# A change to a kernel

A Trainium2 kernel in raw Bass. Each change is traced through the code before it is run; then its result is given, and at the end why.

## The inputs

From the reference program:

~~~python
kernel_name = 'mk_vit_tower_postln_d4_tok_img256_r4_822c09'
~~~

The reference program's inputs, by name, type and shape:

~~~text
x: float32 [16, 3, 96, 96]
L0_tok_W: float32 [64, 768]
L0_tok_b: float32 [64]
L0_attn_ln_w: float32 [64]
L0_attn_ln_b: float32 [64]
L0_attn_Wu: float32 [64, 128]
L0_attn_bu: float32 [128]
L0_attn_Wv: float32 [64, 128]
L0_attn_bv: float32 [128]
L0_attn_Wbase: float32 [64, 128]
L0_attn_bbase: float32 [128]
L0_attn_q_w: float32 [1, 128]
L0_attn_q_b: float32 [1, 128]
L0_attn_k_w: float32 [1, 128]
L0_attn_k_b: float32 [1, 128]
L0_attn_w_rel: float32 [2047]
L0_attn_Wo: float32 [128, 64]
L0_attn_bo: float32 [64]
L0_ffn_gate_w: float32 [64, 8]
L0_ffn_gate_b: float32 [8]
L0_ffn_w1: float32 [8, 64, 256]
L0_ffn_b1: float32 [8, 256]
L0_ffn_w2: float32 [8, 256, 64]
L0_ffn_b2: float32 [8, 64]
L1_attn_nu_log: float32 [64]
L1_attn_theta_log: float32 [64]
L1_attn_gamma_log: float32 [64]
L1_attn_B_re: float32 [64, 64]
L1_attn_B_im: float32 [64, 64]
L1_attn_C_re: float32 [64, 64]
L1_attn_C_im: float32 [64, 64]
L1_ffn_router_w: float32 [8, 64]
L1_ffn_w1: float32 [8, 64, 64]
L1_ffn_b1: float32 [8, 64]
L1_ffn_w2: float32 [8, 64, 64]
L1_ffn_b2: float32 [8, 64]
L2_attn_Wq: float32 [64, 64]
L2_attn_Wk: float32 [64, 64]
L2_attn_Wv: float32 [64, 64]
L2_attn_Wo: float32 [64, 64]
L2_ffn_gamma: float32 [64]
L2_ffn_beta: float32 [64]
L2_ffn_Wr: float32 [64, 8]
L2_ffn_br: float32 [8]
L2_ffn_W1: float32 [8, 64, 128]
L2_ffn_b1: float32 [8, 128]
L2_ffn_W2: float32 [8, 128, 64]
L2_ffn_b2: float32 [8, 64]
L3_attn_W: float32 [64, 64]
L3_ffn_W1: float32 [64, 256]
L3_ffn_b1: float32 [256]
L3_ffn_Wg: float32 [256, 8]
L3_ffn_bg: float32 [8]
L3_ffn_Wd: float32 [8, 256, 64]
L3_ffn_bd: float32 [8, 64]
~~~

## The kernel

This version passes the check below. Parts that the changes do not touch are left out, as marked.

~~~python
from contextlib import ExitStack
import numpy as np
import concourse.bass as bass
from concourse import mybir
ALU = mybir.AluOpType
ACT = mybir.ActivationFunctionType
AX = mybir.AxisListType.X
F32 = mybir.dt.float32
BF16 = mybir.dt.bfloat16
I32 = mybir.dt.int32
P = 128
IMAGES, SIDE, PATCH, CHANNELS = 16, 96, 16, 3
POS = (SIDE // PATCH) ** 2
TOK = IMAGES * POS
D = 64
HALF = TOK // 2
TT, NT = 96, HALF // 96
PER = IMAGES // 2
IN_K = CHANNELS * PATCH * PATCH // P
E = 8
CAP = -(-5 * TOK // (4 * E))
MPE = 1024
HEADS, DH, TOP = 4, 16, 8
SPAD = 40
QT = 5
FT = 5
NEG = -1.0e30
EPS = 1e-5
FMAX = 3.4028234e38
PI = float(np.pi)
WIDTHS = [
# ... lines 32 to 45 left out
OFF = {}
# ... lines 47 to 50 left out
WCOLS = _at
GROUPS = {"tok": ("tok_w", "gamma_log"), "a0": ("bu", "bo_row"), "f0": ("gate_w", "w1_0"), "f0b": ("w2_0", "w2_0"),
          "cen": ("lru_c1", "b2_2"), "r1": ("lru_b1", "w1_1"), "r2": ("wq2", "w1_2"), "r3": ("W3", "Wd")}
CONST_WIDTHS = [("ident", P), ("ident2", P), ("centre", P), ("mean", 2), ("rope_c", POS), ("rope_s", POS), ("sign", 1),
                ("first", E)]
COFF = {}
# ... lines 57 to 60 left out
CCOLS = _at
BCONST_WIDTHS = [("ones_tri", 2 * TT), ("ident", P), ("id2", D), ("selk", QT * P)]
BOFF = {}
# ... lines 64 to 67 left out
BCOLS = _at
SEL1, SEL2 = 2 * E * P, E * P
SEMS = """tok_w const bconst sels maskk patch0 patch1 patch2 patch3 patch4 patch5
# ... lines 71 to 84 left out
def tower(nc, patches, weights, consts, bconsts, sels, maskk, bias3, scratch, out):
    with ExitStack() as ctx:
        def sb(name, shape, dt=F32):
            return ctx.enter_context(nc.sbuf_tensor(name, shape, dt))
        S = {n: ctx.enter_context(nc.semaphore(n)) for n in SEMS}
        X = sb("patch_sb", [P, IN_K, TOK])
        WT = sb("weights_sb", [P, WCOLS])
        CT = sb("consts_sb", [P, CCOLS])
        BT = sb("bconsts_sb", [P, BCOLS], BF16)
        SL = sb("selectors", [P, SEL1 + SEL2], BF16)
        def w(name, rows=P, r0=0):
            a, b = OFF[name]
            return WT[r0:r0 + rows, a:b]
        def c(name, rows=P, r0=0):
            a, b = COFF[name]
            return CT[r0:r0 + rows, a:b]
        def cb(name, rows=P, r0=0):
            a, b = BOFF[name]
            return BT[r0:r0 + rows, a:b]
        HP = sb("h", [P, HALF])
        XN = sb("xn", [P, HALF])
        XC = sb("centred", [P, HALF])
        SQ = sb("squares", [P, HALF])
        SD = sb("std", [P, 4 * NT])
        WRG, BRC = sb("router2_gamma", [P, 2 * E]), sb("router2_bias", [TT, E])
        RS = sb("rstd", [TT, 4 * NT])
        eps = sb("eps", [P, 2])
        ones = sb("ones", [P, HALF])
        csum = sb("row_sums", [P, 32])
        U, B1, B2 = (sb(n, [P, TOK]) for n in ("u_sb", "base_sb", "base_sw_sb"))
        V = sb("v_sb", [P, 8, P])
        QP, QS, KP, KS = (sb(n, [P, TOK]) for n in ("qp", "qs", "kp", "ks"))
        QF, KF = sb("q_rot", [P, TOK]), sb("k_rot", [P, TOK])
        ST, KT = sb("s_biased", [P, 8, POS]), sb("kernel_T", [P, 8, POS])
        UC = sb("u_ctx", [P, TOK])
# ... lines 120 to 127 left out
        CTF = sb("combine_parts_T32", [P, HALF])
        idle_in = sb("idle_operand", [P, 512], BF16)
        RING, GRING = 8, 4
        HR = sb("hidden", [P, RING, 2, HALF])
        HG = sb("hidden_gated", [P, GRING, 2, HALF])
        RY = sb("guard_y", [P, HALF])
# ... lines 134 to 140 left out
        rr = sb("decay", [P, TOK])
        ua, ub = sb("lru_ua", [P, TOK]), sb("lru_ub", [P, TOK])
        wst = sb("lru_state", [P, TOK])
        WC, WS = sb("lru_wc", [P, TOK]), sb("lru_ws", [P, TOK])
        QA = sb("q_parts12", [P, QT * P], BF16)
        QB = sb("q_part3_sel", [P, QT * P], BF16)
        q2b = sb("q2_tmp", [D, QT * P], BF16)
        qres = sb("q_rest", [P, QT * P])
        KB = sb("k_parts_img", [P, POS * D], BF16)
        k1f = sb("k_rest", [TT, NT * P])
        kp3 = sb("k_parts_tok", [TT, 3, NT * P], BF16)
        SC = sb("scores", [P, QT, HEADS, SPAD])
        REP = sb("scores_rest", [P, QT, HEADS, SPAD])
        PR = sb("probs", [P, QT, HEADS, 64])
        top = sb("top8", [P, QT, HEADS, 8])
        X1 = X[:, :, :].rearrange("p k t -> p (k t)")
        SE = X1[:, 0:QT * HEADS * SPAD].rearrange("p (j h s) -> p j h s", j=QT, h=HEADS)
        TE = X1[:, QT * HEADS * SPAD:QT * HEADS * (SPAD + 8)].rearrange("p (j h s) -> p j h s", j=QT, h=HEADS)
        d20 = [sb(f"row_stat{i}", [P, QT * HEADS]) for i in range(2)]
        PT = sb("probs_T", [P, 2, QT * P])
        VB = sb("v_blockdiag", [P, 2, IMAGES, 2 * DH])
        CX = sb("ctx2_sb", [P, HALF])
        XT = sb("x3_T", [P, HALF])
        E3 = sb("exp3_sb", [P, 8, POS])
        S3 = sb("s3_sb", [P, 8, POS])
        r3 = [sb(f"row3_{i}", [P, 8]) for i in range(3)]
        ET = sb("probs3_T", [POS, 8, P])
        HB = sb("h_by_image", [POS, PER, P])
        HH = HR[:, 0:2, :, :].rearrange("p c h n -> p c (h n)")
        BR = sb("bias3_rows", [65, E * D])
        BT3, BR3 = sb("bias3_bf", [65, E * D], BF16), sb("bias3_rest", [65, E * D])
        BD3 = sb("bias3_parts", [65, E * D], BF16)
        one3 = sb("ones_bf", [65, P], BF16)
        YM = X[:, :, :].rearrange("p k t -> p (k t)")[:, 0:FT * (E + 1) * D].rearrange("p (i d e) -> p i d e", e=E + 1, d=D)
        LT = sb("logits3_T", [P, P + 64])
        R = sb("residual", [P, FT, D])
        R2, ss = sb("residual_sq", [P, FT, D]), sb("square_sums", [P, FT])
        O = sb("out_sb", [P, FT, D])
        warm = sb("table_warm", [1, 32])
        PS = ctx.enter_context(nc.psum_tensor("ps", [P, 8, 512], F32))
        ZA, ZB, G, YB, MB = 0, 2, 4, 6, 7
        def two(bank, rows=P, r0=0):
            return PS[r0:r0 + rows, bank:bank + 2, 0:HALF]
        def flat2(bank, n, rows=P):
            return PS[0:rows, bank:bank + 2, :].rearrange("p b f -> p (b f)")[:, 0:n]
        def halves(ap):
            return ap.rearrange("p (h n) -> p h n", h=2)
# ... lines 188 to 194 left out
        def cols(t):
            return slice(t * TT, (t + 1) * TT)
        def rows(h):
            return slice(h * 64, h * 64 + 64)
        def img(b):
            return (b % 2) * 64, b // 2
        FFN = {0: (2 * E, lambda ch: ch // 2), 1: (E // 2, lambda ch: ch), 2: (E, lambda ch: ch)}
        BASE = {0: 0, 1: 2 * E, 2: 2 * E + E // 2}
        GBASE = {0: 0, 1: E, 2: E + E // 2}
        CHUNKS = 2 * E + E // 2 + E
        GATE_AT = {0: [G] * 2 * E, 1: [G, ZA, ZB, G], 2: [G, G, ZA, ZB, G, ZA, ZB, G]}
        block = ctx.enter_context(nc.Block())
        @block.sync
        def _(sp):
            def load(group, sem):
                a, b = OFF[GROUPS[group][0]][0], OFF[GROUPS[group][1]][1]
                sp.dma_start(WT[:, a:b], weights[:, a:b]).then_inc(S[sem], 16)
# ... lines 212 to 235 left out
            for q in range(FT):
                if q < FT - 1:
                    sp.wait_ge(S["out_act"], q + 1)
                else:
                    sp.wait_ge(S["out_dve"], 1)
                if q == 0:
                    for h in range(2):
                        sp.dma_start(out[h * HALF + 2 * P:(h + 1) * HALF, :], O[32 * h:32 * h + 32, 0, :])\
                            .then_inc(S["stored"], 16)
                else:
                    at = ((q - 1) // 2) * HALF + ((q - 1) % 2) * P
                    sp.dma_start(out[at:at + P, :], O[:, q, :]).then_inc(S["stored"], 16)
            sp.wait_ge(S["stored"], 6 * 16)
        @block.gpsimd
        def _(pool):
            steps = [0]
            def link(ins):
                steps[0] += 1
                ins.then_inc(S["pool_step"], 1)
                pool.wait_ge(S["pool_step"], steps[0])
            def gates32(n):
                pool.wait_ge(S["comb_t"], n + 1)
                pool.tensor_copy(CTF[0:6 * E, :], CT3[0:6 * E, :]).then_inc(S["ctf_ready"], 1)
            fills = [(eps[:, 0:1], EPS), (eps[:, 1:2], EPS * EPS), (ones[:, :], 1.0), (SC[:, :, :, :], NEG), (PR[:, :, :, SPAD:64], 0.0), (VB[:, :, :, :], 0.0),
                     (warm[:, :], 0.0), (rr[:, :], 1.0),
                     (ss[:, :], 1.0)]
            for n, (t, value) in enumerate(fills):
                pool.memset(t, value).then_inc(S["filled"], 1)
            pool.wait_ge(S["filled"], len(fills))
            pool.wait_ge(S["lru_exp"], 2)
            link(pool.tensor_scalar(par[:, 4:5], par[:, 2:3], 1.0 / (2 * PI), None, ALU.mult))
            link(pool.tensor_copy(kint[:, :], par[:, 4:5]))
            link(pool.tensor_copy(par[:, 7:8], kint[:, :]))
            hi = float(np.float32(6.28125))
            link(pool.tensor_scalar(par[:, 4:5], par[:, 7:8], -hi, par[:, 2:3], ALU.mult, ALU.add))
            link(pool.tensor_scalar(par[:, 4:5], par[:, 7:8], -(2 * PI - hi), par[:, 4:5], ALU.mult, ALU.add))
            pool.tensor_scalar(par[:, 4:5], par[:, 4:5], 3.1415925, -3.1415925, ALU.min, ALU.max)\
                .then_inc(S["lru_ang"], 1)
            link(pool.memset(ck[:, 0:1], 1.0))
            link(pool.memset(sk[:, 0:1], 0.0))
            link(pool.memset(rr[:, 0:TOK:POS], 0.0))
            gates32(0)
            pool.wait_ge(S["lru_sin"], 2)
            link(pool.tensor_scalar(rr[:, :], rr[:, :], par[:, 1:2], None, ALU.mult))
# ... lines 280 to 283 left out
            while known < POS - 1:
# ... lines 285 to 290 left out
                link(pool.tensor_scalar(ck[:, new], cj, cz, None, ALU.mult))
                link(pool.tensor_scalar(sk[:, new], cj, sz, None, ALU.mult))
                link(pool.tensor_tensor(ck[:, new], ck[:, new], tt1[:, 0:n], ALU.subtract))
                link(pool.tensor_tensor(sk[:, new], sk[:, new], tt2[:, 0:n], ALU.add))
                known += n
            pool.tensor_scalar(Cin[:, :], ck[:, :], par[:, 3:4], None, ALU.mult).then_inc(S["lru_tab"], 1)
            pool.tensor_scalar(Sin[:, :], sk[:, :], par[:, 3:4], c("sign"), ALU.mult, ALU.mult).then_inc(S["lru_tab"], 1)
            pool.tensor_scalar(Cout[:, :], ck[:, :], c("sign"), None, ALU.mult).then_inc(S["lru_tab"], 1)
            pool.tensor_scalar(Sout[:, :], sk[:, :], -1.0, None, ALU.mult).then_inc(S["lru_tab"], 1)
            pool.wait_ge(S["bconst"], 16)
            pool.tensor_copy(KB[0:64, :].rearrange("p (s e) -> p s e", s=POS),
                             cb("id2", 64).unsqueeze(1).to_broadcast([64, POS, D])).then_inc(S["idrep"], 1)
            pool.wait_ge(S["idrep"], 1)
            pool.tensor_copy(QB[64:120, :], cb("selk", 56, 64)).then_inc(S["idrep"], 1)
            pool.wait_ge(S["idrep"], 2)
            gates32(1)
            pool.wait_ge(S["w_r2"], 16)
            pool.tensor_scalar(WRG[:, :], w("Wr"), w("gam2"), None, ALU.mult).then_inc(S["wr_gam"], 1)
            cut = ((0, 3), (3, QT))
            pool.wait_ge(S["topped"], QT * HEADS)
            for a, b in cut:
                pool.tensor_tensor(SE[:, a:b, :, :].rearrange("p j h s -> p (j h) s"),
                                   SC[:, a:b, :, :].rearrange("p j h s -> p (j h) s"),
                                   top[:, a:b, :, 0].rearrange("p j h -> p (j h)").unsqueeze(2)
                                   .to_broadcast([P, (b - a) * HEADS, SPAD]), ALU.subtract).then_inc(S["sub2"], 1)
            pool.wait_ge(S["top_sum"], 1)
            for n, (a, b) in enumerate(cut):
                pool.wait_ge(S["exp2_out"], n + 1)
                pool.tensor_tensor(SE[:, a:b, :, :].rearrange("p j h s -> p (j h) s"),
                                   SE[:, a:b, :, :].rearrange("p j h s -> p (j h) s"),
                                   d20[1][:, a * HEADS:b * HEADS].unsqueeze(2).to_broadcast([P, (b - a) * HEADS, SPAD]),
                                   ALU.mult).then_inc(S["norm2"], 1)
            gates32(2)
            pool.wait_ge(S["bias3_c"], 1)
            link(pool.tensor_copy(BD3[0:1, :], BR[0:1, :]))
            for r in (32, 64):
                link(pool.tensor_copy(BT3[r:r + 1, :], BR[r:r + 1, :]))
            link(pool.tensor_tensor(BD3[32:33, :], BR[32:33, :], BT3[32:33, :], ALU.subtract))
            link(pool.tensor_tensor(BR3[64:65, :], BR[64:65, :], BT3[64:65, :], ALU.subtract))
            link(pool.tensor_copy(BT3[64:65, :], BR3[64:65, :]))
            pool.tensor_tensor(BD3[64:65, :], BR3[64:65, :], BT3[64:65, :], ALU.subtract).then_inc(S["bias3_split"], 1)
        @block.tensor
        def _(pe):
            mm = pe.matmul
            def idle(n, bank):
                for _ in range(n):
                    mm(PS[:, bank, :], idle_in[:, 0:P], idle_in[:, :], start=True, stop=True)
            def variance(k):
                idle(2, ZA)
                pe.wait_ge(S["sq"], k + 1)
                for t in range(NT):
                    last = mm(psVar[:, 2 * t:2 * t + 2], SQ[:, cols(t)], c("mean"), start=True, stop=True)
                last.then_inc(S["var"], 1)
            def broadcast(dst, at):
                for t in range(NT):
                    for h in range(2):
                        last = mm(dst[rows(h), cols(t)], RS[:, at + 2 * t + h:at + 2 * t + h + 1].to_broadcast([TT, D]),
                                  c("ident", TT)[:, 0:TT], start=True, stop=True)
                last.then_inc(S["bc"], 1)
            def spread(k):
                bank = MB if k == 4 else ZA
                idle(1 if k in (1, 3, 4) else 3, bank)
                pe.wait_ge(S["rs"], k + 1)
                broadcast(psBC, 0)
                idle(2, bank)
            def residual(name, stop=False):
                mm(psY, c(name), HP[:, :], start=True, stop=stop, skip_group_check=True)
            def logits(n, src, weight):
                for t in range(NT):
                    last = mm(PS[0:TT, MB, 2 * E * t:2 * E * (t + 1)], src[:, cols(t)], weight, start=True, stop=True)
                last.then_inc(S["logits"], 1)
            def ffn(n, src):
                chunks, gate_of = FFN[n]
                w1 = w(f"w1_{n}").rearrange("p (c f) -> p c f", f=P)
                w2 = w(f"w2_{n}").rearrange("p (c d) -> p c d", d=D)
                sel = (SL[:, 0:SEL1] if n != 1 else SL[:, SEL1:SEL1 + SEL2]).rearrange("p (g h f) -> p g h f", h=2, f=P)
                def up(ch):
                    z = ZA if ch % 2 == 0 else ZB
                    if ch >= 2:
                        pe.wait_ge(S["act_out"], BASE[n] + ch - 1)
                    for h in range(2):
                        last = mm(PS[:, z + h, 0:HALF], w1[rows(h), ch, :], src[rows(h), :], start=True, stop=True)
                    last.then_inc(S["z_done"], 1)
                def gate(g, bank, after=None):
                    if after is not None:
                        pe.wait_ge(S["gated"], BASE[n] + after + 1)
                    for h in range(2):
                        last = mm(PS[:, bank + h, 0:HALF], sel[:, g, h, :], CT3[:, :], start=True, stop=True)
                    last.then_inc(S["gates"], 1)
                def down(ch):
                    pe.wait_ge(S["gated"], BASE[n] + ch + 1)
                    for h in range(2):
                        last = mm(PS[rows(h), YB, 0:HALF], w2[:, ch, :], HG[:, ch % GRING, h, :],
                                  start=False, stop=(ch == chunks - 1), skip_group_check=True)
                    last.then_inc(S["y_done"], 1)
                def bias2(start):
                    pe.wait_ge(S["ctf_ready"], n + 1)
                    if n == 2:
                        pe.wait_ge(S["hp"], 6)
                    mm(psY, w(f"b2_{n}"), CTF[:, :], start=start, stop=False, skip_group_check=True)
# ... lines 391 to 549 left out
            pe.wait_ge(S["cen_c"], 1)
            residual("ident")
            idle(9, MB)
            for which, (name, src) in enumerate((("lru_c1", WC), ("lru_c2", WS))):
                pe.wait_ge(S["lru_w"], which + 1)
                for h in range(2):
# ... lines 556 to 572 left out
            for h in range(2):
                last = mm(PS[:, ZB + h, 0:HALF], w("wq2")[rows(h), :],
                          HP[rows(h), :].rearrange("p (b n) -> p n b", n=POS), start=True, stop=True)
            last.then_inc(S["q_done"], 1)
# ... lines 577 to 582 left out
            last.then_inc(S["v2_done"], 1)
            residual("ident")
            mm(PS[0:TT, MB, 0:E], w("bet2", 64).to_broadcast([64, TT]), w("Wr", 64)[:, 0:E], start=True, stop=True)\
                .then_inc(S["wr_bet_mm"], 1)
            idle(8, ZA + 1)
# ... lines 588 to 594 left out
            for j in range(QT):
                for g in range(j + 1):
                    keys = min(8, POS - 8 * g)
                    if n >= 4:
                        pe.wait_ge(S["score_red"], n - 3)
                    k2 = 120 if g == j else 112
                    mm(PS[:, n % 4, 0:keys * D].rearrange("p (s e) -> p s e", e=D), QA[:, j * P:(j + 1) * P],
                       cb("id2").unsqueeze(1).to_broadcast([P, keys, D]), start=True, stop=False)
                    mm(PS[:, n % 4, 0:keys * D], QB[0:k2, j * P:(j + 1) * P],
                       KB[0:k2, g * 8 * D:(g * 8 + keys) * D], start=False, stop=True).then_inc(S["score_mm"], 1)
                    n += 1
            pe.wait_ge(S["score_red"], n)
            idle(7, MB)
            pe.wait_ge(S["topped"], QT * HEADS)
            idle(7, MB)
            pe.wait_ge(S["top_sum"], 1)
            idle(7, MB)
            pe.wait_ge(S["replaced"], QT * HEADS)
            idle(4, MB)
            pe.wait_ge(S["prob2"], 1)
            for pair in range(2):
                z = flat2(ZA if pair == 0 else ZB, QT * P)
                for j in range(QT):
                    last = pe.transpose(z[:, j * P:(j + 1) * P],
                                        PR[:, j, 2 * pair:2 * pair + 2, :].rearrange("p h s -> p (h s)"), c("ident"))
                last.then_inc(S["prob2_t"], 1)
            idle(3, MB)
            pe.wait_ge(S["prob2_copied"], 2)
            pe.wait_ge(S["v2_ready"], 4)
            for b8 in range(PER):
                for pair in range(2):
                    for h in range(2):
                        src = PT[:, pair, :].rearrange("p (j h n b) -> p h b j n", j=QT, h=2, b=8)
                        last = mm(PS[h * 64 + pair * 32:h * 64 + pair * 32 + 32, MB, b8 * SPAD:(b8 + 1) * SPAD]
                                  .rearrange("p (j n) -> p j n", j=QT),
                                  VB[:, pair, h * PER + b8, :], src[:, h, b8], start=True, stop=True)
            last.then_inc(S["ctx2_done"], 1)
            idle(2, ZA)
            pe.wait_ge(S["ctx2_ready"], 1)
            mm(psY, w("wo2"), CX[:, :], start=False, stop=True, skip_group_check=True).then_inc(S["acc"], 1)
            variance(5)
            pe.wait_ge(S["wr_gam"], 1)
            pe.wait_ge(S["xc"], 6)
            logits(2, XC, WRG[:, :])
# ... lines 639 to 648 left out
            pe.wait_ge(S["hp"], 7)
            mm(PS[:, ZB, 0:HALF], w("W3"), HP[:, :], start=True, stop=True).then_inc(S["x3_done"], 1)
            for b8 in range(PER):
                last = pe.transpose(PS[0:POS, G + b8 // 4, (b8 % 4) * P:(b8 % 4 + 1) * P],
                                    HP[:, b8 * POS:(b8 + 1) * POS], c("ident"))
            last.then_inc(S["h3_t"], 1)
            residual("ident")
            pe.wait_ge(S["x3_ready"], 1)
            for b8 in range(PER):
# ... lines 658 to 662 left out
            last.then_inc(S["s3_done"], 1)
            idle(9, ZB)
            pe.wait_ge(S["p3_ready"], 1)
            pe.wait_ge(S["h3_copied"], 1)
            z = flat2(ZB, 8 * P, POS)
            for q in range(8):
                last = pe.transpose(z[:, q * P:(q + 1) * P], E3[:, q, :], c("ident"))
            last.then_inc(S["p3_t"], 1)
            idle(4, G)
# ... lines 672 to 682 left out
            for ch in range(2):
                for h in range(2):
                    last = mm(PS[:, (ZA if ch == 0 else ZB) + h, 0:HALF], w13[rows(h), ch, :], HP[rows(h), :],
                              start=True, stop=True)
                last.then_inc(S["z_done"], 1)
            def n3(q):
                return 64 if q == 0 else P
            def tok3(q, ch):
                return HH[:, ch, 4 * P:TOK] if q == 0 else HH[:, ch, (q - 1) * P:q * P]
            def y3(q):
                return PS[0:n3(q), 4 if q == 0 else q - 1, :]
# ... lines 694 to 701 left out
            def bias(q):
                mm(y3(q), one3[:, 0:n3(q)], BD3[:, :], start=True, stop=False, skip_group_check=True)
            def part(q, ch):
                return mm(y3(q), tok3(q, ch), wd[:, ch, :], start=False, stop=(ch == 1), skip_group_check=True)
            def logits_T(ch):
                for q in range(1, FT):
                    mm(PS[32 * (q - 1):32 * (q - 1) + E, MB, 0:P], w("Wg")[:, ch * E:(ch + 1) * E], tok3(q, ch),
                       start=False, stop=(ch == 1), skip_group_check=True)
                return mm(PS[0:E, MB, P:P + 64], w("Wg")[:, ch * E:(ch + 1) * E], tok3(0, ch),
                          start=False, stop=(ch == 1), skip_group_check=True)
# ... lines 712 to 730 left out
        def _(act):
            steps = [0]
            def link(ins):
                steps[0] += 1
                ins.then_inc(S["act_step"], 1)
                act.wait_ge(S["act_step"], steps[0])
            def square(k, sem, count):
                act.wait_ge(S[sem], count)
                act.activation(SQ[:, :], psY, ACT.Square).then_inc(S["sq"], 1)
                act.wait_ge(S["var"], k + 1)
                if k == 5:
                    act.activation(SD[0:TT, 2 * NT:4 * NT], psVar, ACT.Sqrt, bias=eps[0:TT, 1:2], scale=1.0 + EPS)\
                       .then_inc(S["sd"], 1)
                act.activation(SD[0:TT, 0:2 * NT], psVar, ACT.Sqrt, bias=eps[0:TT, 0:1]).then_inc(S["sd"], 1)
            tables = [0]
            def table(func):
                tables[0] += 1
                act.activation(warm[:, tables[0]:tables[0] + 1], warm[:, 0:1], func)
            def hidden(n, func, chunk):
                for ch in chunk:
                    at = BASE[n] + ch
                    act.wait_ge(S["z_done"], at + 1)
                    if at >= RING:
                        act.wait_ge(S["gated"], at - RING + 1)
                    act.activation(HR[:, at % RING, :, :], two(ZA if ch % 2 == 0 else ZB), func,
                                   bias=w(f"b1_{n}")[:, ch:ch + 1]).then_inc(S["act_out"], 1)
            act.wait_ge(S["tok_w"], 16)
            link(act.activation(par[:, 0:1], w("nu"), ACT.Exp))
            link(act.activation(par[:, 1:2], par[:, 0:1], ACT.Exp, scale=-1.0))
            act.activation(par[:, 2:3], w("theta"), ACT.Exp).then_inc(S["lru_exp"], 1)
            act.activation(par[:, 3:4], w("gamma_log"), ACT.Exp).then_inc(S["lru_exp"], 1)
            act.wait_ge(S["lru_ang"], 1)
            act.activation(par[:, 5:6], par[:, 4:5], ACT.Sin).then_inc(S["lru_sin"], 1)
# ... lines 764 to 777 left out
            act.wait_ge(S["proj_v"], 1)
            act.activation(V[:, :, :].rearrange("p q e -> p (q e)"), flat2(ZB, 8 * P), ACT.Silu)\
               .then_inc(S["silu_v"], 1)
            act.wait_ge(S["proj_u"], 1)
            act.activation(halves(U[:, :]), two(YB), ACT.Silu, bias=w("bu")).then_inc(S["silu_u"], 1)
            table(ACT.Sqrt)
            square(1, "acc", 2)
            table(ACT.Exp)
            act.wait_ge(S["exp_in"], 1)
            act.activation(ex[0:TT, :, :], t8[0][0:TT, :, :], ACT.Exp).then_inc(S["exp_out"], 1)
            act.wait_ge(S["w_f0"], 16)
            hidden(0, ACT.Relu, range(2 * E))
            table(ACT.Sqrt)
            square(2, "acc", 3)
            square(3, "acc", 4)
            table(ACT.Gelu)
            act.wait_ge(S["w_r1"], 16)
            hidden(1, ACT.Gelu, range(1))
            act.wait_ge(S["exp_in"], 2)
            act.activation(m6[2][0:TT, :], m6[1][0:TT, :], ACT.Tanh, scale=0.5).then_inc(S["exp_out"], 1)
            hidden(1, ACT.Gelu, range(1, E // 2))
            table(ACT.Sqrt)
            square(4, "y_done", BASE[2])
            table(ACT.Exp)
            act.wait_ge(S["v2_done"], 1)
            for hp in range(2):
                for h in range(2):
                    act.activation(VB[hp * 64:hp * 64 + POS, :, h * PER:(h + 1) * PER, hp * DH:(hp + 1) * DH],
                                   PS[hp * 64:hp * 64 + POS, G + h, 0:256].rearrange("p (b a d) -> p a b d", a=2, d=DH),
                                   ACT.Copy).then_inc(S["v2_ready"], 1)
            act.wait_ge(S["top_in"], 1)
            act.activation(TE[:, :, :, :], TE[:, :, :, :], ACT.Exp).then_inc(S["top_out"], 1)
            for n, (a, b) in enumerate(((0, 3), (3, QT))):
                act.wait_ge(S["sub2"], n + 1)
                act.activation(SE[:, a:b, :, :], SE[:, a:b, :, :], ACT.Exp).then_inc(S["exp2_out"], 1)
            table(ACT.Sqrt)
            act.wait_ge(S["prob2_t"], 2)
            act.activation(PT[:, 1, :], flat2(ZB, QT * P), ACT.Copy).then_inc(S["prob2_copied"], 1)
            act.wait_ge(S["ctx2_done"], 1)
            act.activation(CX[:, :].rearrange("p (b n) -> p b n", n=POS),
                           PS[:, MB, 0:PER * SPAD].rearrange("p (b n) -> p b n", n=SPAD)[:, :, 0:POS],
                           ACT.Copy).then_inc(S["ctx2_ready"], 1)
            square(5, "acc", 5)
            table(ACT.Gelu)
            act.wait_ge(S["w_r2"], 16)
            hidden(2, ACT.Gelu, range(1))
            act.wait_ge(S["exp_in"], 3)
            act.activation(m6[2][0:TT, :], m6[1][0:TT, :], ACT.Tanh, scale=0.5).then_inc(S["exp_out"], 1)
            hidden(2, ACT.Gelu, range(1, E))
            table(ACT.Sqrt)
            square(6, "y_done", CHUNKS)
            table(ACT.Exp)
            act.wait_ge(S["x3_done"], 1)
            act.activation(XT[:, :], PS[:, ZB, 0:HALF], ACT.Copy).then_inc(S["x3_ready"], 1)
            act.wait_ge(S["h3_t"], 1)
            act.activation(HB[:, :, :].rearrange("p b d -> p (b d)"), flat2(G, PER * P, POS), ACT.Copy)\
               .then_inc(S["h3_copied"], 1)
            act.wait_ge(S["exp3_in"], 1)
            act.activation(E3[:, :, :], S3[:, :, :], ACT.Exp, scale=float(D) ** -0.5).then_inc(S["exp3_out"], 1)
            table(ACT.Sqrt)
            act.wait_ge(S["p3_t"], 1)
            act.activation(ET[:, :, :].rearrange("p q t -> p (q t)"), flat2(ZB, 8 * P, POS), ACT.Copy)\
               .then_inc(S["p3_copied"], 1)
            square(7, "acc", 6)
            table(ACT.Gelu)
            act.wait_ge(S["w_r3"], 16)
            for ch in range(2):
                act.wait_ge(S["z_done"], CHUNKS + ch + 1)
                for dst, a, b in ((HH[:, ch, 0:4 * P], 0, 2 * P), (HH[:, ch, 4 * P:TOK], 2 * P, HALF)):
                    act.activation(halves(dst), two(ZA if ch == 0 else ZB)[:, :, a:b], ACT.Gelu,
                                   bias=w("b1_3")[:, ch:ch + 1]).then_inc(S["h3_ready"], 1)
            act.wait_ge(S["logits3_T"], 1)
            act.activation(LT[:, :], PS[:, MB, 0:P + 64], ACT.Copy).then_inc(S["logits3_in"], 1)
            table(ACT.Exp)
            act.wait_ge(S["exp_in"], 4)
            act.activation(ex[:, 0:FT, :], t8[0][:, 0:FT, :], ACT.Exp).then_inc(S["exp_out"], 1)
            act.wait_ge(S["hres"], 1)
            act.activation(YM[0:64, 0, :, E], PS[0:64, YB, 0:D], ACT.Copy).then_inc(S["hres_in"], 1)
# ... lines 856 to 858 left out
            def squares3(q):
                p = 64 if q == 0 else P
                act.wait_ge(S["tile3"], q + 1)
                act.activation(R2[0:p, q, :], R[0:p, q, :], ACT.Square, accum_out=ss[0:p, q:q + 1]).then_inc(S["ss"], 1)
            def root3(a, b):
                act.wait_ge(S["ss"], b)
                act.activation(SD[:, a:b], ss[:, a:b], ACT.Sqrt, bias=eps[:, 0:1], scale=1.0 / D).then_inc(S["sd"], 1)
            def out3(q):
                p = 64 if q == 0 else P
                act.activation(O[0:p, q, :], R[0:p, q, :], ACT.Copy, scale=m6[5][0:p, q:q + 1]).then_inc(S["out_act"], 1)
            for q in range(3):
# ... lines 870 to 880 left out
        def _(dve):
            steps = [0]
            def step(ins):
                steps[0] += 1
                ins.then_inc(S["dve_step"], 1)
            def sync():
                dve.wait_ge(S["dve_step"], steps[0])
            def link(ins):
                step(ins)
                sync()
            def centre_rows(a, parts, groups, sem):
                x = WT[0:parts, a:a + groups * D].rearrange("p (g d) -> p g d", d=D)
                link(dve.tensor_reduce(csum[0:parts, 0:groups], x, AX, ALU.add))
                sums = csum[0:parts, 0:groups].unsqueeze(2).to_broadcast([parts, groups, D])
                dve.scalar_tensor_tensor(x, sums, -1.0 / D, x, ALU.mult, ALU.add).then_inc(S[sem], 1)
            def variance(k):
                dve.wait_ge(S["sq"], k + 1)
                dve.tensor_copy(XC[:, :], psY).then_inc(S["xc"], 1)
                dve.wait_ge(S["sd"], k + 1 if k < 5 else k + 2)
                n = 4 * NT if k == 5 else 2 * NT
                dve.reciprocal(RS[:, 0:n], SD[0:TT, 0:n]).then_inc(S["rs"], 1)
            def normalise(k, dst, sem, spread=psBC):
                dve.wait_ge(S["bc"], k + 1 if k < 5 else k + 2)
                dve.tensor_tensor(dst, XC[:, :], spread, ALU.mult).then_inc(S[sem], 1)
            def col(x, p, n):
                return x[0:p, 0:n].unsqueeze(2).to_broadcast([p, n, E])
            def t_(x, p, n):
                return x[0:p, 0:n, :]
            def top_first(dst, score, best, tmp, mxi, p, n):
                link(dve.tensor_tensor(t_(tmp, p, n), t_(score, p, n), col(best, p, n), ALU.is_equal))
                link(dve.tensor_tensor(t_(tmp, p, n), t_(tmp, p, n),
                                       c("first", p).unsqueeze(1).to_broadcast([p, n, E]), ALU.mult))
                link(dve.tensor_reduce(mxi[0:p, 0:n], t_(tmp, p, n), AX, ALU.max))
                link(dve.tensor_tensor(t_(dst, p, n), t_(tmp, p, n), col(mxi, p, n), ALU.is_equal))
            def split_gates(n):
                link(dve.tensor_copy(comb3[:, :, 0:E], comb[0:TT, :, :]))
                link(dve.tensor_tensor(t8[1][0:TT, :, :], comb[0:TT, :, :], comb3[:, :, 0:E], ALU.subtract))
                link(dve.tensor_copy(comb3[:, :, E:2 * E], t8[1][0:TT, :, :]))
                dve.tensor_tensor(comb3[:, :, 2 * E:3 * E], t8[1][0:TT, :, :], comb3[:, :, E:2 * E],
                                  ALU.subtract).then_inc(S["comb_split"], 1)
                dve.wait_ge(S["comb_turned"], n + 1)
                dve.tensor_copy(CT3[0:6 * E, :], psCT).then_inc(S["comb_t"], 1)
                if n == 2:
                    normalise(5, HP[:, :], "hp", psY)
            def top2(n):
# ... lines 926 to 929 left out
                link(dve.tensor_reduce(m6[4][0:p, :], lg[0:p, :, :], AX, ALU.max))
                dve.tensor_tensor(m6[1][0:p, :], m6[4][0:p, :], m6[0][0:p, :], ALU.subtract).then_inc(S["exp_in"], 1)
                top_first(t8[3], lg, m6[4], t8[1], m6[3], p, k)
                dve.wait_ge(S["exp_out"], n + 1)
# ... lines 934 to 939 left out
            def gate_hidden(n):
                chunks, gate_of = FFN[n]
                for ch in range(chunks):
                    at = BASE[n] + ch
                    dve.wait_ge(S["act_out"], at + 1)
                    if at >= GRING:
                        dve.wait_ge(S["y_done"], at - GRING + 1)
                    dve.wait_ge(S["gates"], GBASE[n] + gate_of(ch) + 1)
                    dve.tensor_tensor(HG[:, at % GRING, :, :], HR[:, at % RING, :, :], two(GATE_AT[n][ch]), ALU.mult)\
                       .then_inc(S["gated"], 1)
# ... lines 950 to 973 left out
            def imgs(x):
                return x[:, :].rearrange("p (b n) -> p b n", b=IMAGES)
            def parity(x):
                return x[:, :].rearrange("p (q a n) -> p a q n", a=2, n=POS)
# ... lines 978 to 1019 left out
            def in_order(x):
                return x.rearrange("p (h t) e -> p h t e", h=2)
            def by_tile(x):
                return x.rearrange("p (t h) e -> p h t e", h=2)
# ... lines 1024 to 1052 left out
            def by_image(ap):
                return ap[:, :].rearrange("p (h b n) -> p h b n", h=2, b=8)
            def over_images(tab):
                return tab[:, :].unsqueeze(1).unsqueeze(1).to_broadcast([P, 2, 8, POS])
            dve.wait_ge(S["lru_u"], 1)
            step(dve.tensor_tensor(by_image(ua), two(ZA).rearrange("p h (b n) -> p h b n", b=8), over_images(Cin), ALU.mult))
            dve.wait_ge(S["lru_u"], 2)
            link(dve.tensor_tensor(by_image(ub), two(ZB).rearrange("p h (b n) -> p h b n", b=8), over_images(Sin), ALU.mult))
            link(dve.tensor_tensor(ua[:, :], ua[:, :], ub[:, :], ALU.add))
            link(dve.tensor_tensor_scan(wst[:, :], rr[:, :], ua[:, :], 0.0, ALU.mult, ALU.add))
# ... lines 1063 to 1073 left out
            def by_half(x):
                return x.rearrange("p (h t e) -> p h t e", h=2, t=NT)
            link(dve.tensor_tensor(by_half(k1f[:, :]), psK, RS[:, 0:2 * NT].rearrange("p (t h) -> p h t", h=2)
                                   .unsqueeze(3).to_broadcast([TT, 2, NT, D]), ALU.mult))
            dve.tensor_copy(kp3[:, 0, :], k1f[:, :]).then_inc(S["k_parts"], 1)
            normalise(4, HP[:, :], "hp")
            dve.wait_ge(S["k_parts"], 1)
            link(dve.tensor_tensor(k1f[:, :], k1f[:, :], kp3[:, 0, :], ALU.subtract))
            dve.tensor_copy(kp3[:, 1, :], k1f[:, :]).then_inc(S["k_parts"], 1)
            dve.wait_ge(S["k_parts"], 2)
            dve.tensor_tensor(kp3[:, 2, :], k1f[:, :], kp3[:, 1, :], ALU.subtract).then_inc(S["k_parts"], 1)
            def slots(x, r0=0, n=P):
                return x[r0:r0 + n, :].rearrange("p (j h r) -> p h j r", j=QT, h=2)
            dve.wait_ge(S["q_done"], 1)
            psQ = PS[:, ZB:ZB + 2, 0:320].rearrange("p h (j r) -> p h j r", j=QT)
            dve.tensor_copy(slots(QA), psQ).then_inc(S["q_hi"], 1)
            dve.wait_ge(S["q_hi"], 1)
            link(dve.tensor_tensor(slots(qres), psQ, slots(QA), ALU.subtract))
            dve.tensor_copy(QA[64:128, :], qres[64:128, :]).then_inc(S["q_parts"], 1)
            dve.wait_ge(S["q_parts"], 1)
            dve.tensor_copy(q2b[:, :], qres[0:64, :]).then_inc(S["q_parts"], 1)
            dve.wait_ge(S["q_parts"], 2)
            dve.tensor_tensor(QB[0:64, :], qres[0:64, :], q2b[:, :], ALU.subtract).then_inc(S["q_parts"], 1)
            dve.wait_ge(S["wr_bet_mm"], 1)
            dve.tensor_tensor(BRC[:, :], PS[0:TT, MB, 0:E], w("br", TT), ALU.add).then_inc(S["wr_bet"], 1)
            dve.wait_ge(S["bias3"], 16)
            b3 = BR[:, :].rearrange("p (d e) -> p d e", e=E)
            b3_sums = csum[0:65, 0:E]
            link(dve.tensor_reduce(b3_sums, BR[:, :].rearrange("p (d e) -> p e d", e=E), AX, ALU.add))
            dve.scalar_tensor_tensor(b3, b3_sums.unsqueeze(1).to_broadcast([65, D, E]), -1.0 / D, b3, ALU.mult, ALU.add)\
               .then_inc(S["bias3_c"], 1)
            n = 0
            for j in range(QT):
                for g in range(j + 1):
                    keys = min(8, POS - 8 * g)
                    dve.wait_ge(S["score_mm"], n + 1)
                    dve.tensor_reduce(SC[:, j, :, 8 * g:8 * g + keys].rearrange("p h s -> p s h"),
                                      PS[:, n % 4, 0:keys * D].rearrange("p (s h d) -> p s h d", h=HEADS, d=DH),
                                      AX, ALU.max).then_inc(S["score_red"], 1)
                    n += 1
            dve.wait_ge(S["score_red"], n)
            for j in range(QT):
                for h in range(HEADS):
                    dve.max(top[:, j, h, :], SC[:, j, h, :]).then_inc(S["topped"], 1)
            dve.wait_ge(S["topped"], QT * HEADS)
            te20 = TE[:, :, :, :].rearrange("p j h s -> p (j h) s")
            top20 = top[:, :, :, :].rearrange("p j h s -> p (j h) s")
            dve.tensor_tensor(te20, top20, top20[:, :, 0:1].to_broadcast([P, QT * HEADS, 8]), ALU.subtract)\
               .then_inc(S["top_in"], 1)
            for j in range(QT):
                if j == 2:
                    dve.wait_ge(S["top_out"], 1)
                    link(dve.tensor_reduce(d20[0][:, :], te20, AX, ALU.add))
                    dve.reciprocal(d20[1][:, :], d20[0][:, :]).then_inc(S["top_sum"], 1)
                for h in range(HEADS):
                    dve.match_replace(REP[:, j, h, :], top[:, j, h, :], SC[:, j, h, :], 3 * NEG)\
                        .then_inc(S["replaced"], 1)
            dve.wait_ge(S["replaced"], QT * HEADS)
            dve.wait_ge(S["norm2"], 2)
            dve.scalar_tensor_tensor(PR[:, :, :, 0:SPAD].rearrange("p j h s -> p (j h) s"),
                                     REP[:, :, :, :].rearrange("p j h s -> p (j h) s"), 3 * NEG,
                                     SE[:, :, :, :].rearrange("p j h s -> p (j h) s"), ALU.is_equal, ALU.mult)\
               .then_inc(S["prob2"], 1)
            dve.wait_ge(S["prob2_t"], 1)
            dve.tensor_copy(PT[:, 0, :], flat2(ZA, QT * P)).then_inc(S["prob2_copied"], 1)
            variance(5)
            dve.wait_ge(S["bc"], 6)
            link(dve.tensor_tensor(XN[:, :], XC[:, :], psBC2, ALU.mult))
            dve.tensor_scalar(XN[:, :], XN[:, :], w("gam2"), w("bet2"), ALU.mult, ALU.add).then_inc(S["xn"], 1)
            router(2, None)
            top2(2)
            gate_hidden(2)
            variance(6)
            normalise(6, HP[:, :], "hp")
            dve.wait_ge(S["w_r3"], 16)
            dve.wait_ge(S["bias3_c"], 1)
            wd = w("Wd").rearrange("p (c d e) -> p c d e", c=2, e=E)
            wd_sums = csum[:, E:3 * E].rearrange("p (c e) -> p c e", c=2)
            step(dve.tensor_reduce(wd_sums, w("Wd").rearrange("p (c d e) -> p c e d", c=2, e=E), AX, ALU.add))
            dve.wait_ge(S["s3_done"], 1)
            s3 = PS[:, ZA:ZA + 2, 0:4 * POS].rearrange("p h (q m) -> p h q m", q=4)
            def row3(x):
                return x[:, :].rearrange("p (h q) -> p h q", h=2).unsqueeze(3).to_broadcast([P, 2, 4, POS])
            def by3(x):
                return x[:, :, :].rearrange("p (h q) m -> p h q m", h=2)
            link(dve.tensor_reduce(r3[0][:, :].rearrange("p (h q) -> p h q", h=2), s3, AX, ALU.max))
            dve.tensor_tensor(by3(S3), s3, row3(r3[0]), ALU.subtract).then_inc(S["exp3_in"], 1)
            dve.wait_ge(S["exp3_out"], 1)
            link(dve.tensor_reduce(r3[1][:, :], E3[:, :, :], AX, ALU.add))
# ... lines 1163 to 1165 left out
            for ch in range(2):
                dve.scalar_tensor_tensor(wd[:, ch], wd_sums[:, ch].unsqueeze(1).to_broadcast([P, D, E]), -1.0 / D,
                                         wd[:, ch], ALU.mult, ALU.add).then_inc(S["wd_c"], 1)
            variance(7)
            normalise(7, HP[:, :], "hp")
            dve.wait_ge(S["logits"], 4)
            psL3 = PS[:, G + 1, 0:FT * E].rearrange("p (i e) -> p i e", e=E)
            link(dve.tensor_tensor(lg[:, 0:FT, :], psL3, w("bg").unsqueeze(1).to_broadcast([P, FT, E]), ALU.add))
            link(dve.tensor_reduce(m6[0][:, 0:FT], lg[:, 0:FT, :], AX, ALU.max))
            dve.tensor_tensor(t8[0][:, 0:FT, :], lg[:, 0:FT, :], col(m6[0], P, FT), ALU.subtract).then_inc(S["exp_in"], 1)
            top_first(t8[2], lg, m6[0], t8[1], m6[1], P, FT)
            dve.wait_ge(S["exp_out"], 4)
# ... lines 1178 to 1181 left out
            def rows3(q):
                return 64 if q == 0 else P
            def gated3(q):
                p = rows3(q)
                dve.wait_ge(S["y3_done"], q + 1)
                step(dve.tensor_tensor(YM[0:p, q, :, 0:E],
                                       PS[0:p, 4 if q == 0 else q - 1, :].rearrange("p (d e) -> p d e", e=E),
                                       comb[0:p, q, :].unsqueeze(1).to_broadcast([p, D, E]), ALU.mult))
            def summed3(q):
                p = rows3(q)
                dve.wait_ge(S["hres_in"], 1 if q == 0 else 2)
                sync()
                dve.tensor_reduce(R[0:p, q, :], YM[0:p, q, :, :], AX, ALU.add).then_inc(S["tile3"], 1)
            def rstd3(n, a, b):
                dve.wait_ge(S["sd"], 10 + n)
                dve.reciprocal(m6[5][:, a:b], SD[:, a:b]).then_inc(S["rs"], 1)
# ... lines 1198 to 1206 left out
def _constants():
    cst = np.zeros((P, CCOLS), np.float32)
    bcs = np.zeros((P, BCOLS), np.float32)
    def put(dst, off, name, a, r0=0):
        s, e = off[name]
        dst[r0:r0 + a.shape[0], s:e] = a.reshape(a.shape[0], -1)
# ... lines 1213 to 1223 left out
    put(cst, COFF, "first", np.tile(E - np.arange(E), (P, 1)))
# ... lines 1225 to 1230 left out
    put(bcs, BOFF, "selk", np.tile((np.arange(IMAGES)[:, None] == image) & real, (3, 1)).astype(np.float32), 64)
# ... lines 1232 to 1243 left out
def _pack(i):
    pk = np.zeros((P, WCOLS), np.float32)
    def put(name, a, r0=0):
        s, e = OFF[name]
        pk[r0:r0 + a.shape[0], s:e] = a.reshape(a.shape[0], -1)
    def col(name, a):
        put(name, a.reshape(-1, 1))
    def both(name, a):
        put(name, a)
        put(name, a, 64)
    def diag(name, a):
        r, n = a.shape
        s, e = OFF[name]
        pk[0:r, s:s + n] = a
        pk[r:2 * r, s + n:e] = a
    def over(name, a):
        put(name, np.tile(a.reshape(1, -1), (P, 1)))
    def swap(a):
        return np.concatenate([a[..., 64:], a[..., :64]], -1)
    put("tok_w", i["L0_tok_W"].T.reshape(IN_K, P, D).transpose(1, 0, 2))
    put("tok_b_row", np.tile(i["L0_tok_b"], 2).reshape(1, -1))
# ... lines 1265 to 1283 left out
    put("bo_row", np.tile(i["L0_attn_bo"], 2).reshape(1, -1))
    def parts(name, b2):
        diag(name, np.tile(b2, (3, 1)))
# ... lines 1287 to 1322 left out
def kernel(**inputs):
# ... lines 1324 to 1329 left out
    arrays = {
# ... lines 1331 to 1336 left out
        "bias3": np.tile(i["L3_ffn_bd"].T.reshape(1, -1), (3, 1)).astype(np.float32),
    }
    nc = bacc.Bacc("TRN2", target_bir_lowering=False, num_devices=1)
    args = [nc.dram_tensor(n, a.shape, mybir.dt.from_np(a.dtype), kind="ExternalInput").ap()
            for n, a in arrays.items()]
    scratch = nc.dram_tensor("k_scratch", (3, TOK, D), BF16, kind="Internal").ap()
    out = nc.dram_tensor("out_0", (TOK, D), F32, kind="ExternalOutput").ap()
# ... lines 1344 to 1347 left out
~~~

## The check

Each version is built for the chip and then run in the instruction-level simulator with its race detector on. The run must end, and the outputs must be finite and agree with the reference within bounds. A version can fail by a data race, a semaphore race, a deadlock, NaN or inf, wrong values, a read of memory that it has not written, or a refusal by the build. The simulator fills memory that was never written with NaN and refuses most reads of bytes that still belong to an earlier tile. The race detector takes semaphore waits and drains, with what follows from them, as order. Queue order serves between TensorE's matmuls and transposes, except in the row-tile case below; on another engine it does not order a compute instruction's write after an earlier compute instruction's read, whatever the distance. It also counts as data races, when nothing orders them, two engines on one PSUM bank and 32-partition quadrant, reads included; two matmuls from different row tiles of one tiling mode into one bank and quadrant; and two Pool instructions in which different Q7 cores both read or both write the same 16 partitions, the cores being counted from each operand's start partition. A wait on an engine's compute instruction covers its earlier compute instructions. Most reads of SBUF or PSUM bytes last written under another tensor's name are refused, padding included.

## Change 1, to the kernel above

~~~diff
--- before.py
+++ after.py
@@ -156,6 +156,7 @@
         X1 = X[:, :, :].rearrange("p k t -> p (k t)")
         SE = X1[:, 0:QT * HEADS * SPAD].rearrange("p (j h s) -> p j h s", j=QT, h=HEADS)
         TE = X1[:, QT * HEADS * SPAD:QT * HEADS * (SPAD + 8)].rearrange("p (j h s) -> p j h s", j=QT, h=HEADS)
+        CUT = ((0, 3, 24), (3, QT, SPAD))
         d20 = [sb(f"row_stat{i}", [P, QT * HEADS]) for i in range(2)]
         PT = sb("probs_T", [P, 2, QT * P])
         VB = sb("v_blockdiag", [P, 2, IMAGES, 2 * DH])
@@ -256,9 +257,9 @@
             def gates32(n):
                 pool.wait_ge(S["comb_t"], n + 1)
                 pool.tensor_copy(CTF[0:6 * E, :], CT3[0:6 * E, :]).then_inc(S["ctf_ready"], 1)
-            fills = [(eps[:, 0:1], EPS), (eps[:, 1:2], EPS * EPS), (ones[:, :], 1.0), (SC[:, :, :, :], NEG), (PR[:, :, :, SPAD:64], 0.0), (VB[:, :, :, :], 0.0),
+            fills = [(eps[:, 0:1], EPS), (eps[:, 1:2], EPS * EPS), (ones[:, :], 1.0), (SC[:, :, :, :], NEG), (PR[:, :, :, :], 0.0), (VB[:, :, :, :], 0.0),
                      (warm[:, :], 0.0), (rr[:, :], 1.0),
-                     (ss[:, :], 1.0)]
+                     (REP[:, :, :, :], NEG), (ss[:, :], 1.0)]
             for n, (t, value) in enumerate(fills):
                 pool.memset(t, value).then_inc(S["filled"], 1)
             pool.wait_ge(S["filled"], len(fills))
@@ -306,19 +307,18 @@
             gates32(1)
             pool.wait_ge(S["w_r2"], 16)
             pool.tensor_scalar(WRG[:, :], w("Wr"), w("gam2"), None, ALU.mult).then_inc(S["wr_gam"], 1)
-            cut = ((0, 3), (3, QT))
-            pool.wait_ge(S["topped"], QT * HEADS)
-            for a, b in cut:
-                pool.tensor_tensor(SE[:, a:b, :, :].rearrange("p j h s -> p (j h) s"),
-                                   SC[:, a:b, :, :].rearrange("p j h s -> p (j h) s"),
+            for a, b, keys in CUT:
+                pool.wait_ge(S["topped"], b * HEADS)
+                pool.tensor_tensor(SE[:, a:b, :, 0:keys].rearrange("p j h s -> p (j h) s"),
+                                   SC[:, a:b, :, 0:keys].rearrange("p j h s -> p (j h) s"),
                                    top[:, a:b, :, 0].rearrange("p j h -> p (j h)").unsqueeze(2)
-                                   .to_broadcast([P, (b - a) * HEADS, SPAD]), ALU.subtract).then_inc(S["sub2"], 1)
+                                   .to_broadcast([P, (b - a) * HEADS, keys]), ALU.subtract).then_inc(S["sub2"], 1)
             pool.wait_ge(S["top_sum"], 1)
-            for n, (a, b) in enumerate(cut):
+            for n, (a, b, keys) in enumerate(CUT):
                 pool.wait_ge(S["exp2_out"], n + 1)
-                pool.tensor_tensor(SE[:, a:b, :, :].rearrange("p j h s -> p (j h) s"),
-                                   SE[:, a:b, :, :].rearrange("p j h s -> p (j h) s"),
-                                   d20[1][:, a * HEADS:b * HEADS].unsqueeze(2).to_broadcast([P, (b - a) * HEADS, SPAD]),
+                pool.tensor_tensor(SE[:, a:b, :, 0:keys].rearrange("p j h s -> p (j h) s"),
+                                   SE[:, a:b, :, 0:keys].rearrange("p j h s -> p (j h) s"),
+                                   d20[1][:, a * HEADS:b * HEADS].unsqueeze(2).to_broadcast([P, (b - a) * HEADS, keys]),
                                    ALU.mult).then_inc(S["norm2"], 1)
             gates32(2)
             pool.wait_ge(S["bias3_c"], 1)
@@ -611,13 +611,15 @@
             idle(7, MB)
             pe.wait_ge(S["replaced"], QT * HEADS)
             idle(4, MB)
-            pe.wait_ge(S["prob2"], 1)
-            for pair in range(2):
-                z = flat2(ZA if pair == 0 else ZB, QT * P)
-                for j in range(QT):
-                    last = pe.transpose(z[:, j * P:(j + 1) * P],
-                                        PR[:, j, 2 * pair:2 * pair + 2, :].rearrange("p h s -> p (h s)"), c("ident"))
-                last.then_inc(S["prob2_t"], 1)
+            for n, (a, b, _) in enumerate(CUT):
+                pe.wait_ge(S["prob2"], n + 1)
+                for pair in range(2):
+                    z = flat2(ZA if pair == 0 else ZB, QT * P)
+                    for j in range(a, b):
+                        last = pe.transpose(z[:, j * P:(j + 1) * P],
+                                            PR[:, j, 2 * pair:2 * pair + 2, :].rearrange("p h s -> p (h s)"), c("ident"))
+                    if n == 1:
+                        last.then_inc(S["prob2_t"], 1)
             idle(3, MB)
             pe.wait_ge(S["prob2_copied"], 2)
             pe.wait_ge(S["v2_ready"], 4)
@@ -807,9 +809,9 @@
                                    ACT.Copy).then_inc(S["v2_ready"], 1)
             act.wait_ge(S["top_in"], 1)
             act.activation(TE[:, :, :, :], TE[:, :, :, :], ACT.Exp).then_inc(S["top_out"], 1)
-            for n, (a, b) in enumerate(((0, 3), (3, QT))):
+            for n, (a, b, keys) in enumerate(CUT):
                 act.wait_ge(S["sub2"], n + 1)
-                act.activation(SE[:, a:b, :, :], SE[:, a:b, :, :], ACT.Exp).then_inc(S["exp2_out"], 1)
+                act.activation(SE[:, a:b, :, 0:keys], SE[:, a:b, :, 0:keys], ACT.Exp).then_inc(S["exp2_out"], 1)
             table(ACT.Sqrt)
             act.wait_ge(S["prob2_t"], 2)
             act.activation(PT[:, 1, :], flat2(ZB, QT * P), ACT.Copy).then_inc(S["prob2_copied"], 1)
@@ -1114,7 +1116,7 @@
             dve.wait_ge(S["score_red"], n)
             for j in range(QT):
                 for h in range(HEADS):
-                    dve.max(top[:, j, h, :], SC[:, j, h, :]).then_inc(S["topped"], 1)
+                    dve.max(top[:, j, h, :], SC[:, j, h, 0:8 * (j + 1)]).then_inc(S["topped"], 1)
             dve.wait_ge(S["topped"], QT * HEADS)
             te20 = TE[:, :, :, :].rearrange("p j h s -> p (j h) s")
             top20 = top[:, :, :, :].rearrange("p j h s -> p (j h) s")
@@ -1126,14 +1128,15 @@
                     link(dve.tensor_reduce(d20[0][:, :], te20, AX, ALU.add))
                     dve.reciprocal(d20[1][:, :], d20[0][:, :]).then_inc(S["top_sum"], 1)
                 for h in range(HEADS):
-                    dve.match_replace(REP[:, j, h, :], top[:, j, h, :], SC[:, j, h, :], 3 * NEG)\
+                    dve.match_replace(REP[:, j, h, 0:8 * (j + 1)], top[:, j, h, :], SC[:, j, h, 0:8 * (j + 1)], 3 * NEG)\
                         .then_inc(S["replaced"], 1)
-            dve.wait_ge(S["replaced"], QT * HEADS)
-            dve.wait_ge(S["norm2"], 2)
-            dve.scalar_tensor_tensor(PR[:, :, :, 0:SPAD].rearrange("p j h s -> p (j h) s"),
-                                     REP[:, :, :, :].rearrange("p j h s -> p (j h) s"), 3 * NEG,
-                                     SE[:, :, :, :].rearrange("p j h s -> p (j h) s"), ALU.is_equal, ALU.mult)\
-               .then_inc(S["prob2"], 1)
+            for n, (a, b, keys) in enumerate(CUT):
+                dve.wait_ge(S["replaced"], b * HEADS)
+                dve.wait_ge(S["norm2"], n + 1)
+                dve.scalar_tensor_tensor(PR[:, a:b, :, 0:keys].rearrange("p j h s -> p (j h) s"),
+                                         REP[:, a:b, :, 0:keys].rearrange("p j h s -> p (j h) s"), 3 * NEG,
+                                         SE[:, a:b, :, 0:keys].rearrange("p j h s -> p (j h) s"), ALU.is_equal, ALU.mult)\
+                   .then_inc(S["prob2"], 1)
             dve.wait_ge(S["prob2_t"], 1)
             dve.tensor_copy(PT[:, 0, :], flat2(ZA, QT * P)).then_inc(S["prob2_copied"], 1)
             variance(5)
~~~

### Trace

1. The diff, hunk by hunk.
 - `CUT = ((0, 3, 24), (3, QT, SPAD))` is added: tiles 0-2 use 24 keys and tiles 3-4 use 40.
 - Fills: `PR` is now cleared whole, and `REP` is filled with `NEG` before `ss`. `filled` receives 10 increments instead of 9.
 - Pool: the `SE` subtract and multiply are narrowed to `0:keys`, and the `topped` wait becomes `b * HEADS` (12, then 20).
 - TensorE: the transposes run in two passes under `prob2` >= 1 and >= 2. `prob2_t` is incremented only in the second pass. Banks are 0-3.
 - ScalarE: the `SE` exp is narrowed.
 - VectorE: `max` and `match_replace` run over `0:8 * (j + 1)`. The `PR` product is split in two, with waits `replaced` 12/20 and `norm2` 1/2.

2. Fills. `filled` is raised by Pool only, and Pool waits for `len(fills)` = 10, so its own count follows. Do other engines wait for a fixed number? Any such wait is in left-out lines. The first eight fills keep their places, so a wait for up to 8 means the same. A fixed 9 would now cover `REP` but not `ss`. The only printed users of `ss` are the late `squares3` and `root3` on ScalarE, which has passed `act.wait_ge(S["lru_ang"], 1)`. Pool raises that increment only after its wait for all ten fills, so `ss` is ordered anyway.

3. New overlap: VectorE writes `PR[..., 0:keys]` and `REP[..., 0:8*(j+1)]` over Pool's memsets. For `PR`, `dve.wait_ge(S["norm2"], n + 1)` rests on a Pool instruction issued after Pool's `filled` wait. `REP` is written earlier, at `match_replace` j=0, before any `norm2` wait. What orders it? VectorE multiplies by `Cin` in `lru_ua`, after `dve.wait_ge(S["lru_u"], 1)`. The wait on `lru_tab` itself falls in left-out lines. An order is also printed: the router consumes `exp_out`, and ScalarE raises that after its `lru_ang` wait, which Pool raised after `filled`. More directly, `dve.wait_ge(S["score_mm"], 1)` follows a matmul over `QB` and `KB` rows that depend on Pool's `idrep` copies. The `lru_ang` to ScalarE to VectorE chain suffices. `REP` is ordered.

4. Keys per tile. The score loop writes `SC[:, j, :, 8*g : 8*g+keys]` for g = 0..j.
 - j=0: keys 0-7. j=2: keys 0-23. j=4: g=4 gives keys = min(8, 36-32) = 4, so 32-35 are written and 36-39 stay `NEG`.
 - `8 * (j + 1)` is 8, 16, 24, 32, 40. It contains every written key, and everything dropped was `NEG`.
 - Every read element of `SC` is written by the memset or the reduce.

5. Is an eight-element input enough for `dve.max` at j=0? It yields eight values from eight, so no output lacks a source. `Max8` is described with eight comparators; the Trainium skill does not say that more input is required. `match_replace` finds eight values among eight.

6. Does the top-8 set change values? Take tile 0, query 0: one real key and seven that the diagonal mask lowers. Before, the seven remaining picks came from masked keys or `NEG` padding; now only from masked keys. Both sit far below the real score, so their exp is 0 and neither the `te20` sum nor `PR` changes. The exact mask constant is in left-out lines. The old code already took exp of those same keys in `SE` and relied on masked ones vanishing for ordinary rows. For j=1 and query 15 there are 16 real keys and the choice is identical. For queries in tile 0 with fewer than eight real keys, masked keys marked `3 * NEG` multiply an `SE` of 0.

7. Unselected and uncovered positions in `PR`. For tile 0, the product reads `REP[..., 0:24]`. Positions 0-7 come from `match_replace`; 8-23 hold the `NEG` fill, which is not equal to `3 * NEG`, giving 0 times a finite `SE`. `SE` at 8-23 is exp(`NEG` - top) = 0. Tile 3 positions 32-39 behave likewise with keys = 40. Positions 24-63 of tiles 0-2 and 40-63 of tiles 3-4 are the zero memset. Transposes read all 64 per head, and all are written. `SE[:, 0:3, :, 24:40]` holds old patch data, and no printed instruction reads it in this phase.

8. Early Pool subtract. `pool.wait_ge(S["topped"], b * HEADS)` with b=3 is 12. The increments come from VectorE's `max` sequence alone, so 12 means j=0..2 are complete, and `top[:, 0:3]` is stable while VectorE writes `top[:, 3:5]`. `SC` is only read from here on: VectorE waited for `score_red` 15 before the first `max`. `SE` occupies floats 0-799 of `X1` and `TE` starts at 800, so VectorE's `te20` write does not touch it. Earlier patch reads of `X` lie well before: the scores depend on them.

9. Semaphore walk, cut 0: `sub2`=1, exp gives `exp2_out`=1, Pool multiplies after `top_sum` 1, `norm2`=1. Cut 1: `sub2`, `exp2_out` and `norm2` become 2. ScalarE waits for `top_in` first, which VectorE raises after 20 `max` results and independently of `sub2`. `top_sum` needs `top_out`, which precedes ScalarE's `sub2` waits. No cycle appears. VectorE's first product waits for `replaced` 12 and `norm2` 1, reading tiles 0-2 while Pool may still multiply `SE[:, 3:5]`; the bytes are disjoint.

10. TensorE passes. Could pass 0 hit a bank in use? It writes bank 0 (j=0..2, columns 0-383) and bank 2. The last readers of banks 0-3 were the score reduces, closed by `pe.wait_ge(S["score_red"], n)`; idle matmuls are on TensorE itself and use MB. Pass 1 writes bank 0 column 384, bank 1, then banks 2 and 3. `prob2_t` reaches 1 after pair 0's last transpose in pass 1, which covers pass 0 too. VectorE then reads banks 0-1 while TensorE writes 2-3. ScalarE waits for 2. Returning to bank 0 with another transpose clears bits only, not data, and nothing there accumulates.

11. While TensorE reads `PR[:, 0:3]`, VectorE writes `PR[:, 3:5]`: disjoint, and pass 1 waits for `prob2` 2. Later, VectorE writes `YM` over the `SE` bytes it read itself. It passed `prob2_t` 1, which now implies that TensorE saw `prob2` 2, so both products are finished.

12. Shapes. Merging `(j h)` needs j stride = 4 × h stride: `PR` 256 = 4·64, `REP` and `SE` 160 = 4·40. Slicing the last dimension leaves this intact, and each operand has three dimensions. `top` broadcasts to `[P, 12, 24]` and `[P, 8, 40]`, matching. All operands are SBUF for Pool. In Python, `n`, `a`, `b` and `_` are rebound; the printed later code does not use the old values. No buffer is added.

13. Weighing. Step 3's chain for `REP` was first stated loosely. Corrected: the router's `dve.wait_ge(S["exp_out"], n + 1)` follows ScalarE's `act.wait_ge(S["lru_ang"], 1)`, and Pool raises `lru_ang` behind `pool.wait_ge(S["filled"], len(fills))`. That closes it. The riskiest new access is the first product's read of `REP[:, 0:3, :, 8:24]`, bytes that only the fill writes at j=0; the same chain closes it. The residual risk is the hidden mask constant and hidden waits on `filled`. The forecast is that the version passes.

Verdict before the run: it passes the check (chance of passing: 90 in 100).

### Result

The version passed the check.

## Why change 1 passed

A near version read memory that it had not written, or went out of bounds:

~~~text
RuntimeError: Attempt to read data for sbuf tensor scores_rest (id: 83) accessed memory that's partially uninitialized
~~~

From that version to this one:

~~~diff
--- before.py
+++ after.py
@@ -260,5 +260,5 @@
             fills = [(eps[:, 0:1], EPS), (eps[:, 1:2], EPS * EPS), (ones[:, :], 1.0), (SC[:, :, :, :], NEG), (PR[:, :, :, :], 0.0), (VB[:, :, :, :], 0.0),
                      (warm[:, :], 0.0), (rr[:, :], 1.0),
-                     (REP[:, 0:3, :, :], NEG), (ss[:, :], 1.0)]
+                     (REP[:, :, :, :], NEG), (ss[:, :], 1.0)]
             for n, (t, value) in enumerate(fills):
                 pool.memset(t, value).then_inc(S["filled"], 1)
~~~

`REP` used to be written in full: each `match_replace` covered all 40 keys. After the change it writes only `REP[:, j, h, 0:8 * (j + 1)]`, that is 8, 16, 24, 32 and 40 keys. The products still read rectangles: 24 keys of tiles 0 to 2, then 40 keys of tiles 3 and 4. So keys 8 to 23 of tile 0, 16 to 23 of tile 1 and 32 to 39 of tile 3 have no writer but a fill.

The line that keeps this right is `(REP[:, :, :, :], NEG)`. The near version had `(REP[:, 0:3, :, :], NEG)`, which leaves tile 3, keys 32 to 39, unwritten. The message names `scores_rest`, the tensor of `REP`. The read is likely the second product's, which spans `REP[:, a:b, :, 0:keys]` with 3, 5 and 40.

The value is right too: `NEG` is not `3 * NEG`, so `is_equal` gives 0 and the finite `SE` is multiplied away.

The fill comes before the reads. Pool waits for all of `filled` before it raises `lru_ang`, ScalarE waits for that before it raises `exp_out`, and VectorE waits for `exp_out` in `top2`, whose calls before `match_replace` are in left-out lines. For the products' reads a printed wait is enough: `dve.wait_ge(S["norm2"], n + 1)`, which Pool raises after its wait for `filled`. The rule, that such a read of never-written bytes is refused, comes from the check and the message; the coverage comes from the code.

On a chip. No chip run of this version is shown, and a pass in the simulator leaves that open.

The trace in hindsight. Steps 3 and 7 decided it: the fill is ordered before VectorE's use, and "Tile 3 positions 32-39 behave likewise with keys = 40" names the very bytes that the near version left out. 

Step 13 named keys 8 to 23 of tile 0 as the riskiest read. Those are covered even by the near version's fill; the gap that broke there was in tile 3.

Step 2's doubt about fixed `filled` waits and step 6's about the mask constant rested on left-out lines, as did step 3's side remark on `score_mm`. The pass settles the first two for the simulator; the `score_mm` remark was not needed.

To carry over. When per-tile writes shrink to a staircase while a later read takes a rectangle over several tiles, list for each tile the columns between its own width and the rectangle's, and find the fill that covers them and the waits that order it.
